# A change to a kernel

A Trainium2 kernel in Tile for eight cores. Each change is traced through the code before it is run; then its result is given, and at the end why.

## The inputs

From the reference program:

~~~python
kernel_name = 'mk_macaron_d1_jaxref_r8_1ba0fc'
_drawn_inputs = setup_float32
def setup_float32(seed: int=0):
    np.random.seed(seed)
    _w = jnp.asarray
    def _L0_attn_setup():
        import jax, jax.numpy as jnp
        import numpy as np
        DIM = 128
        HEADS = 16
        DIM_HEAD = 64
        INNER = HEADS * DIM_HEAD
        EPS = 1e-10
        def safe_softmax(s):
            m = jnp.max(s, axis=-1, keepdims=True)
            e = jnp.exp(s - m)
            return e / (jnp.sum(e, axis=-1, keepdims=True) + EPS)
        key = jax.random.key(0)
        ks = jax.random.split(key, 6)
        B, N = (4, 256)
        x = jax.random.normal(ks[0], (B, N, DIM), dtype=jnp.float32)
        s_in = 1.0 / np.sqrt(DIM)
        s_inner = 1.0 / np.sqrt(INNER)
        Wq = jax.random.uniform(ks[1], (INNER, DIM), jnp.float32, -s_in, s_in)
        Wk = jax.random.uniform(ks[2], (INNER, DIM), jnp.float32, -s_in, s_in)
        Wv = jax.random.uniform(ks[3], (INNER, DIM), jnp.float32, -s_in, s_in)
        Wo = jax.random.uniform(ks[4], (DIM, INNER), jnp.float32, -s_inner, s_inner)
        bo = jax.random.uniform(ks[5], (DIM,), jnp.float32, -s_inner, s_inner)
        return {'x': x, 'Wq': Wq, 'Wk': Wk, 'Wv': Wv, 'Wo': Wo, 'bo': bo}
    _L0_attn_in = _L0_attn_setup()
    def _L0_ffn_setup():
        import jax, jax.numpy as jnp
        import numpy as np
        TOP_K = 8
        key = jax.random.key(0)
        k0, k1, k2, k3, k4 = jax.random.split(key, 5)
        B, S, D, E, F = (4, 256, 128, 64, 96)
        scale = 0.02
        return {'hidden_states': jax.random.normal(k0, (B, S, D), dtype=jnp.float32), 'gate_w': jax.random.normal(k1, (E, D), dtype=jnp.float32) * scale, 'gate_proj': jax.random.normal(k2, (E, D, F), dtype=jnp.float32) * scale, 'up_proj': jax.random.normal(k3, (E, D, F), dtype=jnp.float32) * scale, 'down_proj': jax.random.normal(k4, (E, F, D), dtype=jnp.float32) * scale}
    _L0_ffn_in = _L0_ffn_setup()
    _d = {'L0_attn_x': _L0_attn_in['x'], 'L0_attn_Wq': _L0_attn_in['Wq'], 'L0_attn_Wk': _L0_attn_in['Wk'], 'L0_attn_Wv': _L0_attn_in['Wv'], 'L0_attn_Wo': _L0_attn_in['Wo'], 'L0_attn_bo': _L0_attn_in['bo'], 'L0_ffn_gate_w': _L0_ffn_in['gate_w'], 'L0_ffn_gate_proj': _L0_ffn_in['gate_proj'], 'L0_ffn_up_proj': _L0_ffn_in['up_proj'], 'L0_ffn_down_proj': _L0_ffn_in['down_proj']}
    _x0 = _d['L0_attn_x']
    _d['L0_attn_x'] = jax.random.normal(jax.random.fold_in(jax.random.key(0), 1), (16, 256, 128), dtype=_x0.dtype)
    del _x0
    return _d
def setup_float32(seed=0):
    import zlib
    import numpy as np
    out = dict(_drawn_inputs(seed))
    spreads = {}
    factors = {'L0_attn_Wq': 4.633,
     'L0_attn_Wk': 4.598,
     'L0_attn_bo': 2.804,
     'L0_ffn_gate_w': 8.0,
     'L0_ffn_gate_proj': 8.0,
     'L0_ffn_up_proj': 8.0,
     'L0_ffn_down_proj': 8.0}
    for name, (base, spread) in spreads.items():
        noise = np.random.default_rng([zlib.crc32(name.encode()), seed]).standard_normal(out[name].shape)
        drawn = base * np.exp(spread * noise) if base else spread * noise
        out[name] = jnp.asarray(drawn.astype(out[name].dtype))
    for name, factor in factors.items():
        out[name] = (out[name] * factor).astype(out[name].dtype)
    return out
def setup_inputs():
    return {k: jnp.asarray(v).astype(jnp.bfloat16) for k, v in setup_float32(0).items()}
~~~

## The kernel

This version passes the check below.

~~~python
from itertools import islice, zip_longest
from concourse import mybir
import concourse.bass as bass
from concourse.masks import make_identity
ACT = mybir.ActivationFunctionType
ALU = mybir.AluOpType
AX = mybir.AxisListType
ET = mybir.EngineType
BF = mybir.dt.bfloat16
F32 = mybir.dt.float32
PSUM = bass.MemoryType.PSUM
NCORES = 8
E, F, D = 64, 96, 128
NJ, NC3 = 16, 3
LN_EPS = 1e-5
SM_EPS = 1e-10
def input_shard_spec():
    return {"L0_attn_x": (("core_a", "core_b", "hbm"), None, None)}
def kernel(tc, ins, outs):
    nc = tc.nc
    out = outs[0][:, :, :]
    ins = {k: v[tuple(slice(None) for _ in v.shape)] for k, v in ins.items()}
    x_in = ins["L0_attn_x"]
    wg_in = ins["L0_ffn_gate_proj"]
    wu_in = ins["L0_ffn_up_proj"]
    wd_in = ins["L0_ffn_down_proj"]
    with (
        tc.sbuf_pool(name="const", bufs=1) as cp,
        tc.sbuf_pool(name="work", bufs=2) as wp,
        tc.tile_pool(name="psA", bufs=6, space=PSUM) as psA,
        tc.tile_pool(name="psY", bufs=2, space=PSUM) as psY,
        tc.manual_schedule(engines={ET.SP, ET.Activation}),
    ):
        def spdma(out, in_):
            return nc.sync.dma_start(out=out, in_=in_)
        xb = cp.tile([128, 2, 2, D], BF, name="xb")
        for b in range(2):
            spdma(xb[:, b], x_in[b].rearrange("(p c) d -> p c d", c=2))
        gwn = cp.tile([E, D], BF, name="gwn")
        spdma(gwn[:], ins["L0_ffn_gate_w"][:, :])
        wg = cp.tile([128, E * F], BF, name="wg")
        wu = cp.tile([128, E * F], BF, name="wu")
        wd = cp.tile([128, NJ, NC3 * D], BF, name="wd")
        wd_v = wd_in.rearrange("e f d -> (e f d)").rearrange("(j p q) -> p j q", p=128, q=NC3 * D)
        def load_gu(e0, e1):
            for w, src in ((wg, wg_in), (wu, wu_in)):
                spdma(w[:, e0 * F:e1 * F].rearrange("p (e f) -> p e f", f=F),
                      src[e0:e1].rearrange("e d f -> d e f"))
        def load_d(j0, j1):
            spdma(wd[:, j0:j1], wd_v[:, j0:j1])
        load_gu(0, 4)
        load_gu(4, 12)
        load_gu(12, 24)
        load_gu(24, 32)
        load_d(0, 3)
        load_gu(32, 40)
        warm = cp.tile([128, 1], F32, name="warm")
        nc.vector.memset(warm[:], 0.0)
        nc.scalar.activation(warm[:], warm[:], ACT.Silu)
        id32 = cp.tile([128, 128], F32, name="id32")
        make_identity(nc, id32[:])
        idb = cp.tile([128, 128], BF, name="idb")
        nc.scalar.copy(idb[:], id32[:])
        onec = cp.tile([128, 1], BF, name="onec")
        nc.vector.memset(onec[:], 1.0)
        mhalf = cp.tile([128, 1], F32, name="mhalf")
        nc.vector.memset(mhalf[:], -0.5)
        ones1 = cp.tile([1, 128], BF, name="ones1")
        nc.vector.memset(ones1[:], 1.0)
        vt = [cp.tile([128, 2, 16, 65], BF, name=f"v{b}") for b in range(2)]
        for b in range(2):
            nc.gpsimd.memset(vt[b][:, :, :, 64:65], 1.0)
        gwT = cp.tile([128, E], F32, name="gwT")
        zz = cp.tile([128, 512], BF, name="zz")
        nc.vector.memset(zz[:], 0.0)
        for _ in range(11):
            pz = psA.tile([128, 512], F32, name="pz", tag="a")
            nc.tensor.matmul(pz[:], lhsT=zz[:, 0:128], rhs=zz[:], start=True, stop=True)
        pace = [1]
        def W(k):
            for _ in range(k * pace[0]):
                yield
        def flat(ap):
            return ap.rearrange("p a t -> p (a t)")
        def layernorm(x, xh, C, lw=2):
            st = wp.tile([128, C, 6], F32, name=f"st{C}")
            mv = wp.tile([128, C, 2], F32, name=f"mv{C}")
            for c in range(C):
                nc.vector.bn_stats(st[:, c], x[:, c])
            for c in range(C):
                nc.vector.bn_aggr(mv[:, c], st[:, c])
            rs = wp.tile([128, C], F32, name=f"rs{C}")
            nc.vector.tensor_scalar(rs[:], mv[:, :, 1], LN_EPS, None, ALU.add)
            for k in range(0, C, 2):
                nc.gpsimd.tensor_tensor(out=rs[:, k:k + 2], in0=rs[:, k:k + 2], in1=mhalf[:].to_broadcast([128, 2]),
                                        op=ALU.pow)
            yield from W(lw)
            for c in range(C):
                nc.vector.tensor_scalar(xh[:, c], x[:, c], mv[:, c, 0:1], rs[:, c:c + 1], ALU.subtract, ALU.mult)
        def route_x(x, xT, C, box, lw=2, lx=1):
            xh = wp.tile([128, C, D], F32, name=f"xh{C}")
            yield from layernorm(x, xh, C, lw)
            yield from W(lx)
            xT32 = wp.tile([128, C, 128], F32, name=f"xT32{C}")
            for k in range(0, C, 2):
                pt = psA.tile([128, 2, 128], F32, name="pt", tag="a")
                for c in range(2):
                    nc.tensor.transpose(pt[:, c], xh[:, k + c], id32[:])
                nc.scalar.copy(xT[:, 128 * k:128 * k + 256], flat(pt[:]))
                nc.vector.tensor_copy(xT32[:, k:k + 2], pt[:])
            box.append(xT32)
        def route_w(xT32, C, tagn, post, exp=False, lag=2):
            pl = psA.tile([128, C, E], F32, name="pl", tag="a")
            for c in range(C):
                nc.tensor.matmul(pl[:, c], lhsT=xT32[:, c], rhs=gwT[:], start=True, stop=True)
            lg = wp.tile([128, C, E], F32, name=f"lg{C}")
            nc.vector.tensor_copy(lg[:], pl[:])
            m8 = wp.tile([128, C, 8], F32, name=f"m8{C}")
            lr = wp.tile([128, C, E], F32, name=f"lr{C}")
            nm = wp.tile([128, C], F32, name=f"nm{C}")
            th = wp.tile([128, C, E], F32, name=f"th{C}")
            ee = wp.tile([128, C, E], F32, name=f"ee{C}")
            for c in range(C):
                nc.vector.max(m8[:, c], lg[:, c])
            nc.vector.tensor_scalar(nm[:], m8[:, :, 0], -1.0 if exp else -0.5, None, ALU.mult)
            yield from W(1)
            for c in range(C):
                nc.scalar.activation(th[:, c], lg[:, c], ACT.Exp if exp else ACT.Tanh, bias=nm[:, c:c + 1],
                                     scale=1.0 if exp else 0.5)
                nc.vector.match_replace(lr[:, c], m8[:, c], lg[:, c], -3.0e38)
            nc.vector.tensor_tensor(out=lr[:], in0=lr[:], in1=lg[:], op=ALU.not_equal)
            yield from W(1)
            if exp:
                nc.vector.tensor_tensor(out=ee[:], in0=th[:], in1=lr[:], op=ALU.mult)
            else:
                nc.vector.tensor_scalar(lg[:], th[:], -1.0, 1.0, ALU.mult, ALU.add)
                nc.vector.scalar_tensor_tensor(ee[:], th[:], 1.0, lr[:], ALU.add, ALU.mult)
                for k in range(0, C, 2):
                    nc.vector.reciprocal(lg[:, k:k + 2], lg[:, k:k + 2])
                yield from W(1)
                nc.vector.tensor_tensor(out=ee[:], in0=ee[:], in1=lg[:], op=ALU.mult)
            sm = wp.tile([128, C], F32, name=f"sm{C}")
            nc.vector.tensor_reduce(out=sm[:], in_=ee[:], axis=AX.X, op=ALU.add)
            nc.vector.reciprocal(sm[:], sm[:])
            cw = wp.tile([128, C, E], BF, name=f"cw{C}")
            for c in range(C):
                nc.vector.tensor_scalar(cw[:, c], ee[:, c], sm[:, c:c + 1], 0.5, ALU.mult, ALU.mult)
            yield from W(lag)
            pc = psA.tile([E, C, 128], BF, name="pc", tag="a")
            for c in range(C):
                nc.tensor.transpose(pc[:, c], cw[:, c], idb[:])
            cwT = wp.tile([E, C * 128], BF, name=f"cwT{C}")
            nc.vector.tensor_copy(cwT[:], flat(pc[:]))
            dr = nc.dram_tensor(f"cw_{tagn}", [E, C * 128], BF)
            spdma(dr[:, :], cwT[:])
            post(dr)
        def spread(dr, wb):
            for i in range(4):
                spdma(wb[32 * i:32 * i + 32], dr[i::4, :].unsqueeze(0).to_broadcast([32, NJ, 256]))
        wgv = wg[:].rearrange("p (j i c) -> p j c i", c=NC3, i=128)
        wuv = wu[:].rearrange("p (j i c) -> p j c i", c=NC3, i=128)
        class Ffn:
            def __init__(self, units, xT, wb, y, done, pool_of, sfx="", su_bufs=11, h_bufs=10, early=False):
                self.units, self.xT, self.wb, self.y, self.done = units, xT, wb, y, done
                self.pool_of, self.sfx, self.su_bufs, self.h_bufs, self.early = pool_of, sfx, su_bufs, h_bufs, early
                self.su, self.h = {}, {}
            def gu(self, n, m):
                j, b = self.units[n]
                if m == 0 and n not in self.su:
                    self.su[n] = wp.tile([128, 6, 256], BF, name="su" + self.sfx, bufs=self.su_bufs)
                g = psA.tile([128, 512], F32, name="g", tag="a")
                u = psA.tile([128, 512], F32, name="u", tag="a")
                for w, p in ((wgv, g), (wuv, u)):
                    if b is None:
                        nc.tensor.matmul(p[:], lhsT=w[:, j, m], rhs=self.xT[:], start=True, stop=True)
                    else:
                        for k in range(2):
                            q = 2 * m + k
                            nc.tensor.matmul(p[:, 256 * k:256 * k + 256], lhsT=w[:, 2 * j + q // 3, q % 3],
                                             rhs=self.xT[:, 256 * b:256 * b + 256], start=True, stop=True)
                s = wp.tile([128, 512], BF, name="s", bufs=4)
                nc.scalar.activation(s[:], g[:], ACT.Silu)
                so = flat(self.su[n][:, 2 * m:2 * m + 2])
                if m == 2 or (self.early and 3 * n + m < 7):
                    ub = wp.tile([128, 512], BF, name="ub", bufs=3)
                    nc.scalar.copy(ub[:], u[:])
                    (nc.gpsimd if self.early and n < 5 else nc.vector).tensor_mul(so, s[:], ub[:])
                else:
                    nc.vector.tensor_mul(so, s[:], u[:])
            def jb(self, v, i):
                j, b = self.units[v]
                return (j, i) if b is None else (2 * j + i, b)
            def hm(self, v, i):
                jj, bb = self.jb(v, i)
                assert bb + (0 if self.early else 2) in ready
                sv = self.su[v][:, i::2] if self.units[v][1] is None else self.su[v][:, 3 * i:3 * i + 3]
                if (v, i) not in self.h:
                    self.h[v, i] = wp.tile([128, 3, 256], BF, name="h" + self.sfx, bufs=self.h_bufs)
                (nc.gpsimd if self.pool_of(v, i) else nc.vector).tensor_mul(
                    self.h[v, i][:], sv, self.wb[:, bb, jj].unsqueeze(1).to_broadcast([128, 3, 256]))
            def down(self, v, i, c3, t):
                jj, bb = self.jb(v, i)
                if bb not in self.y:
                    self.y[bb] = psY.tile([128, 2, D], F32, name="y", tag="y")
                nc.tensor.matmul(
                    self.y[bb][:, t], lhsT=self.h[v, i][:, c3, 128 * t:128 * t + 128],
                    rhs=wd[:, jj, c3 * D:c3 * D + D],
                    start=(jj == 0 and c3 == 0 and t == 0),
                    stop=(jj == NJ - 1 and c3 == NC3 - 1), skip_group_check=True)
                if jj == NJ - 1 and c3 == NC3 - 1 and t == 1:
                    self.done(bb)
                if c3 == NC3 - 1 and t == 1:
                    del self.h[v, i]
            def run(self, hsched, dlag=0.0, dmin={}):
                N = len(self.units)
                dsched, pool_t = {}, 0.0
                for n in sorted(hsched):
                    for v in hsched[n]:
                        pool_t = max(pool_t, n + 0.3 + (dlag if n < 11 else 0.0))
                        pool_t += 0.7 * (self.pool_of(v, 0) + self.pool_of(v, 1))
                        dsched.setdefault(max(int(pool_t) + 1, dmin.get(v, 0)), []).append(v)
                for n in range(max(max(dsched), N - 1) + 1):
                    downs = [(v, i, c3, t) for v in dsched.get(n, []) for i in range(2)
                             for c3 in range(NC3) for t in range(2)]
                    for m in range(3):
                        if n < N:
                            self.gu(n, m)
                        if m == 0:
                            for v in hsched.get(n, []):
                                self.hm(v, 0)
                                self.hm(v, 1)
                                self.su[v] = None
                        for d in downs[(len(downs) * m) // 3:(len(downs) * (m + 1)) // 3]:
                            self.down(*d)
                        yield
        wnat, wT = {}, {}
        def load_attn_weights():
            for n in ("q", "k", "v"):
                wnat[n] = cp.tile([128, 8, D], BF, name=f"wn{n}")
                spdma(wnat[n][:], ins[f"L0_attn_W{n}"].rearrange("(a p) d -> p a d", p=128))
            wnat["o"] = cp.tile([128, 8, D], BF, name="wno")
            spdma(wnat["o"][:], ins["L0_attn_Wo"].rearrange("p (a d) -> p a d", d=D))
            bo2 = cp.tile([1, 2, D], BF, name="bo2")
            for c in range(2):
                spdma(bo2[:, c], ins["L0_attn_bo"].unsqueeze(0))
            return bo2
        def prep_attn_weights():
            for n in ("q", "k", "v", "o"):
                wT[n] = cp.tile([128, 8, D], BF, name=f"wT{n}")
                for hf in range(2):
                    p = psA.tile([128, 4, D], BF, name="pw", tag="a")
                    for a in range(4):
                        nc.tensor.transpose(p[:, a], wnat[n][:, 4 * hf + a], idb[:])
                    if n == "q":
                        nc.scalar.mul(wT[n][:, 4 * hf:4 * hf + 4], p[:], 0.125)
                    else:
                        nc.scalar.copy(wT[n][:, 4 * hf:4 * hf + 4], p[:])
                    yield
        rl = cp.tile([128, 2, 8, 2, 2], F32, name="rl")
        class Attn:
            def __init__(self, b):
                self.b = b
                self.qk, self.pe, self.o, self.oT = {}, {}, {}, {}
            def pre(self, x):
                b = self.b
                xh = wp.tile([128, 2, D], BF, name="xhb")
                yield from layernorm(x, xh, 2)
                yield from W(1)
                pt = psA.tile([128, 2, 128], BF, name="pta", tag="a")
                for c in range(2):
                    nc.tensor.transpose(pt[:, c], xh[:, c], idb[:])
                self.xT = wp.tile([128, 256], BF, name="xTa")
                nc.vector.tensor_copy(self.xT[:], flat(pt[:]))
                yield from W(1)
                for hp in range(2):
                    self.proj(hp)
                    yield
                for c in range(2):
                    for hf in range(2):
                        self.vproj(c, hf)
                        yield
                self.bias()
                for hp in range(2, 8):
                    self.proj(hp)
                    yield
            def vproj(self, c, hf):
                pv = psA.tile([128, 8, 64], F32, name="pv", tag="a")
                nc.tensor.matmul(flat(pv[:]), lhsT=self.xT[:, 128 * c:128 * c + 128],
                                 rhs=flat(wT["v"][:, 4 * hf:4 * hf + 4]), start=True, stop=True)
                nc.scalar.copy(vt[self.b][:, c, 8 * hf:8 * hf + 8, 0:64], pv[:])
            def bias(self):
                self.po = psY.tile([128, 2, D], F32, name="po", tag="y")
                nc.tensor.matmul(flat(self.po[:]), lhsT=ones1[:], rhs=flat(bo2[:]),
                                 start=True, stop=False, skip_group_check=True)
            def proj(self, hp):
                pqk = psA.tile([128, 2, 256], F32, name="pqk", tag="a")
                nc.tensor.matmul(pqk[:, 0], lhsT=wT["q"][:, hp], rhs=self.xT[:], start=True, stop=True)
                nc.tensor.matmul(pqk[:, 1], lhsT=wT["k"][:, hp], rhs=self.xT[:], start=True, stop=True)
                qk = wp.tile([128, 2, 256], BF, name="qk", bufs=16)
                nc.vector.tensor_copy(qk[:], pqk[:])
                self.qk[hp] = qk
            def scores(self, hp):
                qk = self.qk.pop(hp)
                ss = [psA.tile([128, 2, 256], F32, name=f"s{h}", tag="a") for h in "ab"]
                for kc in range(2):
                    for hh, s in enumerate(ss):
                        r = slice(64 * hh, 64 * hh + 64)
                        nc.tensor.matmul(s[:, kc], lhsT=qk[r, 1, 128 * kc:128 * kc + 128], rhs=qk[r, 0],
                                         start=True, stop=True)
                pe = wp.tile([128, 2, 2, 256], BF, name="pe", bufs=4)
                for hh, s in enumerate(ss):
                    nc.scalar.activation(pe[:, hh], s[:], ACT.Exp)
                self.pe[hp] = pe
            def scores_safe(self, hp):
                qk = self.qk.pop(hp)
                pe = wp.tile([128, 2, 2, 256], BF, name="pe", bufs=4)
                for hh in range(2):
                    r = slice(64 * hh, 64 * hh + 64)
                    s = psA.tile([128, 2, 256], F32, name="sq", tag="a")
                    for qc in range(2):
                        nc.tensor.matmul(s[:, qc], lhsT=qk[r, 0, 128 * qc:128 * qc + 128], rhs=qk[r, 1],
                                         start=True, stop=True)
                    nmx = wp.tile([128, 2], F32, name="nmx")
                    nc.vector.tensor_reduce(out=nmx[:], in_=s[:], axis=AX.X, op=ALU.max)
                    nc.vector.tensor_scalar(nmx[:], nmx[:], -1.0, None, ALU.mult)
                    p = wp.tile([128, 2, 256], BF, name="pq")
                    for qc in range(2):
                        nc.scalar.activation(p[:, qc], s[:, qc], ACT.Exp, bias=nmx[:, qc:qc + 1])
                    pT = psA.tile([128, 2, 256], BF, name="pT", tag="a")
                    for kc in range(2):
                        for qc in range(2):
                            nc.tensor.transpose(pT[:, kc, 128 * qc:128 * qc + 128], p[:, qc, 128 * kc:128 * kc + 128],
                                                idb[:])
                    nc.vector.tensor_copy(pe[:, hh], pT[:])
                self.pe[hp] = pe
            def av(self, hp):
                pe = self.pe.pop(hp)
                pav = psA.tile([128, 2, 2, 65], F32, name="pav", tag="a")
                for hh in range(2):
                    for qc in range(2):
                        for kc in range(2):
                            nc.tensor.matmul(pav[:, qc, hh], lhsT=pe[:, hh, kc, 128 * qc:128 * qc + 128],
                                             rhs=vt[self.b][:, kc, 2 * hp + hh], start=(kc == 0), stop=(kc == 1))
                r = rl[:, self.b, hp].unsqueeze(3)
                nc.vector.tensor_scalar(r, pav[:, :, :, 64:65], SM_EPS, None, ALU.add)
                nc.vector.reciprocal(r, r)
                o = wp.tile([128, 2, 2, 64], BF, name="o", bufs=4)
                nc.vector.tensor_mul(o[:], pav[:, :, :, 0:64], r.to_broadcast([128, 2, 2, 64]))
                self.o[hp] = o
            def outt(self, hp):
                o = self.o.pop(hp)
                pot = psA.tile([128, 2, 128], BF, name="pot", tag="a")
                for qc in range(2):
                    nc.tensor.transpose(pot[:, qc], o[:, qc].rearrange("p h d -> p (h d)"), idb[:])
                oT = wp.tile([128, 2, 128], BF, name="oT", bufs=4)
                nc.scalar.copy(oT[:], pot[:])
                self.oT[hp] = oT
            def outp(self, hp):
                oT = self.oT.pop(hp)
                for qc in range(2):
                    nc.tensor.matmul(self.po[:, qc], lhsT=oT[:, qc], rhs=wT["o"][:, hp],
                                     start=False, stop=(hp == 7), skip_group_check=True)
        x1 = cp.tile([128, 2, 2, D], F32, name="x1")
        x2 = cp.tile([128, 2, 2, D], F32, name="x2")
        x3 = [cp.tile([128, 2, D], BF, name=f"x3{b}") for b in range(2)]
        every = [cp.tile([128, 8, 2 * D], BF, name=f"every{b}") for b in range(2)]
        xTs = [cp.tile([128, 512], BF, name=f"xT{i}") for i in range(2)]
        wbs = [cp.tile([128, 2, NJ, 256], BF, name="wb")] * 2
        jobs = []
        ready = set()
        def drive(main, starts={}, speed=1):
            for k, _ in enumerate(main):
                for f in starts.get(k, []):
                    jobs.append(f())
                for _ in range(speed):
                    for g in list(jobs):
                        if next(g, jobs) is jobs:
                            jobs.remove(g)
        rt = [[], []]
        xr = [route_x(xb[:, b], xTs[0][:, 256 * b:256 * b + 256], 2, rt[b]) for b in range(2)]
        for _ in zip_longest(*xr):
            pass
        pg = psA.tile([128, E], BF, name="pg", tag="a")
        nc.tensor.transpose(pg[:], gwn[:], idb[:E, :E])
        nc.vector.tensor_copy(gwT[:], pg[:])
        drs = []
        def start(b):
            yield from route_w(rt[b][0], 2, f"a{b}", drs.append, lag=4)
            if len(drs) == 2:
                load_gu(40, 48)
                for k in range(2):
                    spread(drs[k], wbs[0][:, k])
                    ready.add(k)
                load_d(3, 7)
                load_gu(48, 64)
                load_d(7, 16)
        bo2 = None
        def aloads():
            nonlocal bo2
            bo2 = load_attn_weights()
            yield
        att = [Attn(b) for b in range(2)]
        def done1(b):
            nc.vector.tensor_add(x1[:, b], y1[b][:], xb[:, b])
            jobs.append(att[b].pre(x1[:, b]))
        y1 = {}
        units1 = [(j, None) for j in range(6)] + [(j, 0) for j in range(3, 8)] + [(j, 1) for j in range(3, 8)]
        hs1 = {8: [0, 1], 9: [2, 3], 10: [4, 5], 11: [6, 7], 12: [8, 9], 13: [10, 11], 14: [12, 13], 15: [14], 16: [15]}
        ffn1 = Ffn(units1, xTs[0], wbs[0], y1, done1,
                   lambda v, i: i == 0 and v % 3 != 0 and v not in (10, 14, 15), early=True).run(hs1, 1.0)
        drive(islice(ffn1, 48), {0: [lambda: start(0), lambda: start(1)], 18: [aloads],
                                 33: [prep_attn_weights]})
        jobs.append(ffn1)
        nc.scalar.activation(warm[:], warm[:], ACT.Exp)
        def route2(b, tag="b"):
            nc.vector.tensor_add(x2[:, b], att[b].po[:], x1[:, b])
            bx = []
            yield from route_x(x2[:, b], xTs[1][:, 256 * b:256 * b + 256], 2, bx, 2 + b, 1 + b)
            yield from W(1 + 2 * b)
            yield from route_w(bx[0], 2, f"{tag}{b}", lambda dr: spread(dr, wbs[1][:, b]), exp=(b == 0), lag=2 + 3 * b)
            ready.add(b + 2)
        seq = [(b, hp) for b in range(2) for hp in range(8)]
        def astep(i):
            if i < len(seq):
                att[seq[i][0]].scores(seq[i][1])
            if 1 <= i <= len(seq):
                att[seq[i - 1][0]].av(seq[i - 1][1])
            if 3 <= i < len(seq) + 3:
                att[seq[i - 3][0]].outt(seq[i - 3][1])
            if i >= 4:
                att[seq[i - 4][0]].outp(seq[i - 4][1])
                if seq[i - 4][1] == 7:
                    jobs.append(route2(seq[i - 4][0]))
        def amain():
            for i in range(len(seq)):
                while seq[i][1] not in att[seq[i][0]].qk:
                    yield
                astep(i)
                yield
        def atail():
            for i in range(len(seq), len(seq) + 4):
                astep(i)
                yield
        pace[0] = 2
        drive(amain(), speed=3)
        pace[0] = 1
        ov = out.rearrange("(r b) (p c) d -> b p r c d", b=2, c=2)
        ov = out.rearrange("(r b) (p c) d -> b p r c d", b=2, c=2)
        def send(b, k):
            cc.remote_dma_broadcast_einops(every[b][:], flat(x3[b][:]), remote_sem=cc.sems[k], repeat="R p f -> S p R f")
            cc.wait_inc(cc.sems[k], 16, acquire=[every[b][:]])
            spdma(ov[b], every[b][:].rearrange("p r (c d) -> p r c d", c=2))
        def done2(b):
            nc.vector.tensor_add(x3[b][:], y2[b][:], x2[:, b])
            send(b, b)
        okn = cp.tile([1, 1], mybir.dt.int32, name="okn")
        oks = cp.tile([128, 8], BF, name="oks")
        oka = cp.tile([128, 8, 8], BF, name="oka")
        def check():
            mx = wp.tile([128, 2], F32, name="mx")
            rf = rl[:].rearrange("p b h q k -> p (b h q k)")
            nc.vector.tensor_reduce(out=mx[:, 0:1], in_=rf, axis=AX.X, op=ALU.max)
            nc.vector.tensor_reduce(out=mx[:, 1:2], in_=rf, axis=AX.X, op=ALU.min)
            yield from W(1)
            nc.vector.tensor_scalar(mx[:, 0:1], mx[:, 0:1], 1.0e2, None, ALU.is_le)
            nc.vector.scalar_tensor_tensor(oks[:], mx[:, 1:2].to_broadcast([128, 8]), 1.0e-30,
                                           mx[:, 0:1].to_broadcast([128, 8]), ALU.is_ge, ALU.mult)
            cc.remote_dma_broadcast_einops(oka[:], oks[:], remote_sem=cc.sems[4], repeat="R p f -> S p R f")
            cc.wait_inc(cc.sems[4], 16, acquire=[oka[:]])
            yield from W(12)
            pk = psA.tile([1, 8, 8], F32, name="pk", tag="a")
            nc.tensor.matmul(flat(pk[:]), lhsT=onec[:], rhs=flat(oka[:]), start=True, stop=True)
            okf = wp.tile([1, 1], F32, name="okf")
            nc.vector.tensor_reduce(out=okf[:], in_=flat(pk[:]), axis=AX.X, op=ALU.min)
            nc.vector.tensor_copy(okn[:], okf[:])
        y2 = {}
        units2 = [(j, b) for b in range(2) for j in range(8)]
        hs2 = {2: [0], 3: [1, 2]}
        hs2.update({n + 1: [n] for n in range(3, 16)})
        jobs.append(atail())
        nc.scalar.activation(warm[:], warm[:], ACT.Silu)
        f2 = Ffn(units2, xTs[1], wbs[1], y2, done2, lambda v, i: (i == 0 or v % 4 == 0) and v not in (14, 15))
        def again():
            y2.clear()
            for b in range(2):
                att[b] = Attn(b)
                for _ in att[b].pre(x1[:, b]):
                    pass
                for hp in range(8):
                    att[b].scores_safe(hp)
                    att[b].av(hp)
                    att[b].outt(hp)
                    att[b].outp(hp)
                for _ in route2(b, "c"):
                    pass
            fa = Ffn(units2, xTs[1], wbs[1], y2, lambda b: nc.vector.tensor_add(x3[b][:], y2[b][:], x2[:, b]),
                     lambda v, i: i == 0)
            for _ in fa.run({n + 1: [n] for n in range(16)}):
                pass
            for b in range(2):
                send(b, 2 + b)
        with tc.collective(replica_groups=[list(range(8))], shared_outs=[e[:] for e in every] + [oka[:]], sems=5) as cc:
            drive(f2.run(hs2), {6: [check]})
            assert not jobs
            good = nc.values_load(okn[0:1, 0:1], min_val=0, max_val=128)
            with tc.If(good < 128):
                again()
~~~

## The check

Each version is built for the chip and then run in the instruction-level simulator with its race detector on. The run must end, and the outputs must be finite and agree with the reference within bounds. A version can fail by a data race, a semaphore race, a deadlock, NaN or inf, wrong values, a read of memory that it has not written, or a refusal by the build. The simulator fills memory that was never written with NaN and refuses most reads of bytes that still belong to an earlier tile. Tile gives a tile its slot at its first write; tiles of one tag take their slots in the order in which the code first writes them, while other ready work may be reordered; a deadlock over slots is found when the kernel is built.

## Change 1, to the kernel above

~~~diff
--- before.py
+++ after.py
@@ -363,7 +363,7 @@
         x1 = cp.tile([128, 2, 2, D], F32, name="x1")
         x2 = cp.tile([128, 2, 2, D], F32, name="x2")
         x3 = [cp.tile([128, 2, D], BF, name=f"x3{b}") for b in range(2)]
-        every = [cp.tile([128, 8, 2 * D], BF, name=f"every{b}") for b in range(2)]
+        every = [cp.tile([128, 8, 2 * D], BF, name=f"every{b}") for b in range(4)]
         xTs = [cp.tile([128, 512], BF, name=f"xT{i}") for i in range(2)]
         wbs = [cp.tile([128, 2, NJ, 256], BF, name="wb")] * 2
         jobs = []
@@ -447,9 +447,9 @@
         ov = out.rearrange("(r b) (p c) d -> b p r c d", b=2, c=2)
         ov = out.rearrange("(r b) (p c) d -> b p r c d", b=2, c=2)
         def send(b, k):
-            cc.remote_dma_broadcast_einops(every[b][:], flat(x3[b][:]), remote_sem=cc.sems[k], repeat="R p f -> S p R f")
-            cc.wait_inc(cc.sems[k], 16, acquire=[every[b][:]])
-            spdma(ov[b], every[b][:].rearrange("p r (c d) -> p r c d", c=2))
+            cc.remote_dma_broadcast_einops(every[k][:], flat(x3[b][:]), remote_sem=cc.sems[k], repeat="R p f -> S p R f")
+            cc.wait_inc(cc.sems[k], 16, acquire=[every[k][:]])
+            spdma(ov[b], every[k][:].rearrange("p r (c d) -> p r c d", c=2))
         def done2(b):
             nc.vector.tensor_add(x3[b][:], y2[b][:], x2[:, b])
             send(b, b)
@@ -503,5 +503,5 @@
             drive(f2.run(hs2), {6: [check]})
             assert not jobs
             good = nc.values_load(okn[0:1, 0:1], min_val=0, max_val=128)
-            with tc.If(good < 128):
+            with tc.If(good < 129):
                 again()
~~~

### Trace

1. Hunks in order.
 - Hunk 1: `every` grows from two to four tiles of `[128, 8, 256]` BF in `cp`, named every0 to every3. `shared_outs=[e[:] for e in every] + [oka[:]]` now lists five buffers.
 - Hunk 2: `send(b, k)` writes, acquires and reads `every[k]` instead of `every[b]`. Semaphore `cc.sems[k]` and source `x3[b]` are unchanged.
 - Hunk 3: the branch test becomes `good < 129`.

2. Space. Each new tile takes 8·256·2 = 4096 B per partition, 8192 B in all.
 - Const: wg, wu, wd 36864; wb 16384; every 16384; wnat and wT 16384; vt 8320; x1, x2, x3 5120; xTs 2048; the rest about 4640. Sum about 106144.
 - Work: su 11·3072 = 33792; h 15360; qk 16384; pe 8192; s and ub 7168; routing and layernorm 10240; pq, o, oT 6144; xhb and xTa 2048; small 192. Sum 99520.
 - Total about 205664 B. The Trainium skill's SBUF page gives about 208 KiB usable, 212992 B. About 7 KiB stays free.

3. Indices. `done2` calls `send(b, b)`, so k is 0 and 1. `again` calls `send(b, 2 + b)`, so k is 2 and 3. `check` uses `cc.sems[4]`. With `sems=5` and four tiles, all indices are in range, and each semaphore serves one broadcast per core and one wait to 16.

4. Which way does the branch go? `okn` is the minimum over eight columns of a sum of 128 flags, at most 128, and `max_val=128` agrees. So `good < 129` holds on every core and `again()` always runs. All eight cores therefore send on sems 2 and 3, and no wait lacks a peer.

5. Could a fast core's second broadcast land in a slow core's buffer while that core still stores its first result? The second goes to `every[2]` and `every[3]`, while the first store reads `every[0]` or `every[1]`. No byte is shared. Nothing else touches every2 or every3 before `acquire=[every[k][:]]`, and the store follows that acquire.

6. Now the code that really runs. `y2.clear()` forces new y tiles. For b=0, `pre` runs to its end: eight `proj` tiles out of 16 qk slots, four `vproj`, and `bias`, which first writes `po` in psY. For hp=0: `scores_safe`, `av`, `outt`, `outp`; each pops its own entry, so one pe, o and oT is live. hp=7 ends the `po` group.

7. Are the safe scores laid out properly? `s[:, qc]` has queries on partitions and 256 keys free. The maximum is taken along X, negated, and used as bias. `pT[:, kc, 128*qc:...]` is the transpose of `p[:, qc, 128*kc:...]`, so keys are on partitions, as `av` reads in `pe[:, hh, kc, ...]`. Both score operands start at partition 0 or 64 together. The 0.125 sits in `wT["q"]`. The transposes write bf16 into a bf16 tile, unit step and even length.

8. `route2(b, "c")` makes new names cw_c0 and cw_c1, rewrites `x2[:, b]`, xTs[1] and the wb half. Its second branch with tanh gives (1+t)/(1−t), which is the same exponential. `ready` already holds 2 and 3.

9. Slots and accumulation in `fa`. psY order is po0, po1, y0, y1 on two slots; each po is read by its `route2` before y0 is written. Unit 0: `gu` at n=0, `hm` at n=1, `down` no earlier than that `hm`. Unit 8 begins y1; unit 15 has `hm` at n=16. su holds about two of 11 slots, h at most a few of 10. The start flag occurs only at jj=0, c3=0, t=0; t=1 finds cleared bits and overwrites, which is the PSUM page's rule for disjoint columns. No slot cycle appears.

10. Does the second pass overwrite `x3[b]` under the first broadcast, or `ov[b]` under the first store? The printed lines have no hand-written wait for either. Issue order on SP proves nothing, as the Trainium skill's DMA page says. The orders come from Tile's tracking of reads and writes, which covers x3 as an operand of the broadcast and `out` as the store's destination. How the broadcast signals local read completion is not printed; this remains a risk and not a finding.

11. Weighing. Space fits, indices fit, all cores take the same branch, and the recomputed values are the same function. The riskiest new access is the second broadcast into a peer; `every[k]` with its own semaphore closes it. The residual risk is the rewrite of x3 and out inside the block, or the always-true test in the builder. The forecast is a pass.

Verdict before the run: it passes the check (chance of passing: 73 in 100).

### Result

The version passed the check.

## Why change 1 passed

A near version failed with a data race:

~~~text
concourse.bass_interp.WorkerRaceCondition: Worker process crashed during simulation: 1 (exit code 1), 2 (exit code 1), 3 (exit code 1), 4 (exit code 1), 5 (exit code 1), 6 (exit code 1), 7 (exit code 1), 8 (exit code 1)
Worker 1 raised bass_rust.RaceCondition: Multi-core race on every0_177: prior op issued by core 0, current op issued by core 7 (detected on core 0)
WRITE(every0_177) without proper synchronization with prior op READ(every0_177) that updates DMAHW6_88 to 96, but this WRITE only waited on DMAHW6_88 >= 80. The prior op is SDMA packets on HWDGE queue of SP (qSPDynamicHW) engines 0,1,2,3,4,5,6,7,8,9,10,11,12,13,14,15 (#46 on engine 0).
[cut]
~~~

From that version to this one:

~~~diff
--- before.py
+++ after.py
@@ -364,5 +364,5 @@
         x2 = cp.tile([128, 2, 2, D], F32, name="x2")
         x3 = [cp.tile([128, 2, D], BF, name=f"x3{b}") for b in range(2)]
-        every = [cp.tile([128, 8, 2 * D], BF, name=f"every{b}") for b in range(2)]
+        every = [cp.tile([128, 8, 2 * D], BF, name=f"every{b}") for b in range(4)]
         xTs = [cp.tile([128, 512], BF, name=f"xT{i}") for i in range(2)]
         wbs = [cp.tile([128, 2, NJ, 256], BF, name="wb")] * 2
@@ -448,7 +448,7 @@
         ov = out.rearrange("(r b) (p c) d -> b p r c d", b=2, c=2)
         def send(b, k):
-            cc.remote_dma_broadcast_einops(every[b][:], flat(x3[b][:]), remote_sem=cc.sems[k], repeat="R p f -> S p R f")
-            cc.wait_inc(cc.sems[k], 16, acquire=[every[b][:]])
-            spdma(ov[b], every[b][:].rearrange("p r (c d) -> p r c d", c=2))
+            cc.remote_dma_broadcast_einops(every[k][:], flat(x3[b][:]), remote_sem=cc.sems[k], repeat="R p f -> S p R f")
+            cc.wait_inc(cc.sems[k], 16, acquire=[every[k][:]])
+            spdma(ov[b], every[k][:].rearrange("p r (c d) -> p r c d", c=2))
         def done2(b):
             nc.vector.tensor_add(x3[b][:], y2[b][:], x2[:, b])
~~~

The change makes `again()` run on every core, since `okn` is at most 128 and the test is now `good < 129`. Each core therefore broadcasts each of its own two blocks, `x3[0]` and `x3[1]`, twice. The easiest break is the second push landing in a peer's buffer while that peer's first store, `spdma(ov[b], ...)`, still reads it. A sender's own dependencies cannot cover this: `cc.wait_inc(cc.sems[k], 16, ...)` makes this core's later uses of the acquired buffer wait, and tells no sender that a peer has finished reading.

The passing version sends to `every[k]` with k 2 and 3 on the second pass and has four tiles, so no byte of the second push is one that a first store reads.

The near version lacks just that. Its second push reused `every[b]`, and the message names it: a WRITE of `every0_177` issued by core 7, against a prior READ by SDMA packets on the SP queue of core 0, which bring `DMAHW6_88` to 96 while the write waited only for 80. The read is likely the first `spdma(ov[b], ...)` of b=0. The rule comes from the message and the settled semantics of `wait_inc`.

On a chip. No chip run of this version is shown, and a pass in the simulator leaves that open.

The trace in hindsight. The forecast was right. Step 5 decided it: a fast core's second push lands in `every[2]` or `every[3]`, which no first store reads; step 4 had shown that this push always happens. Step 4 miscounts: `pk` is `[1, 8, 8]`, so `okn` is the minimum over 64 column sums, eight equal ones from each core, and not over eight columns; each sum is still at most 128, so its conclusion stands. The sums of step 2 hold: 8·256·2 = 4096 B per tile, 8192 B added. Step 10 left open how `x3[b]` and `ov[b]` are ordered between the passes, on Tile's unprinted tracking; the result settles for the simulator that no race was reported there. Step 11's doubt about the always-true test is settled too: the build accepted it.

To carry over. When a change makes a core push a second time, check that the peers' destination bytes are not still being read by a store after the first push: `wait_inc` orders only the receiver's own accesses, so the second push needs other buffers or a signal back.
